# A change to a kernel

A Trainium2 kernel in Tile for eight cores. Each change is traced through the code before it is run; then its result is given, and at the end why.

## The inputs

From the reference program:

~~~python
kernel_name = 'mk_seq_postln_d1_jaxref_r4_d1227e'
~~~

The reference program's inputs, by name, type and shape, before any split over the cores:

~~~text
L0_attn_x: bfloat16 [4, 512, 512]
L0_attn_Wq: bfloat16 [512, 2048]
L0_attn_Wk: bfloat16 [512, 2048]
L0_attn_Wv: bfloat16 [512, 2048]
L0_attn_Wproj: bfloat16 [2048, 512]
L0_attn_q_rms_w: bfloat16 [128]
L0_attn_k_rms_w: bfloat16 [128]
L0_attn_subln_w: bfloat16 [128]
L0_ffn_w_router: bfloat16 [512, 8]
L0_ffn_w_fc: bfloat16 [8, 512, 512]
L0_ffn_w_proj: bfloat16 [8, 512, 512]
~~~

## The kernel

This version passes the check below.

~~~python
import math
import numpy as np
import concourse.bass as bass
from concourse import mybir
BF = mybir.dt.bfloat16
F32 = mybir.dt.float32
I32 = mybir.dt.int32
AF = mybir.ActivationFunctionType
ALU = mybir.AluOpType
AX = mybir.AxisListType
EPS = 1e-5
D = 128
NH = 8
NE = 8
SAFE_W = 34.0 / math.sqrt(D)
def input_shard_spec():
    return {
        "L0_attn_x": (("core_a", "core_b"), None, None),
        "L0_attn_Wq": (None, "hbm"),
        "L0_attn_Wk": (None, "hbm"),
        "L0_attn_Wv": (None, "hbm"),
        "L0_attn_Wproj": ("hbm", None),
    }
def _slope(h):
    return 2.0 ** (-0.5 * (h + 1))
def _groups(slot):
    if slot < 2:
        return [(j, j + 1, 128 * j + 64) for j in range(4)]
    return [(0, 2, 128), (2, 4, 384)]
def _bias_columns():
    cols = {}
    for h in range(4):
        for i in range(4):
            for (j0, j1, ref) in _groups(h):
                if j1 > i:
                    cols.setdefault((h, 128 * i - ref), len(cols))
    return cols
BCOLS = _bias_columns()
NB = len(BCOLS)
def _tables():
    import ml_dtypes
    p = np.arange(128, dtype=np.float64)
    t = np.zeros((8, 128, NB + 16 + 8), np.float32)
    for r in range(8):
        for (h, delta), c in BCOLS.items():
            t[r, :, c] = _slope(h + 8 * (r % 2)) * (p + delta)
        for i in range(4):
            for h in range(4, 8):
                f = np.exp(_slope(h + 8 * (r % 2)) * (p + 128 * i - 256)).astype(np.float32)
                t[r, :, NB + 4 * i + h - 4] = f.astype(ml_dtypes.bfloat16).astype(np.float32)
        for h in range(8):
            t[r, :, NB + 16 + h] = _slope(h + 8 * (r % 2))
    return t
def _const_matrices():
    c = np.zeros((128, 4, 128), np.float32)
    c[:, 0] = np.eye(128)
    for R in range(8):
        for q in range(16):
            for j in range(2):
                c[R * 16 + q, 1 + j, j * 64 + (R // 2) * 16 + q] = 1.0
    c[:, 3] = 1.0
    return c
def kernel(tc, ins, outs):
    nc = tc.nc
    import ml_dtypes
    x, Wq, Wk, Wv, Wp = (ins["L0_attn_" + n] for n in ("x", "Wq", "Wk", "Wv", "Wproj"))
    out = outs[0]
    nc.scalar.preload_act_table_set("natural_log_exp_and_others")
    pid = nc.sync.partition_id()
    cmat_d = nc.inline_tensor(_const_matrices().astype(ml_dtypes.bfloat16), name="cmat_d")
    tab_d = nc.inline_tensor(_tables(), name="tab_d")
    groups = [list(range(8))]
    with (
        tc.sbuf_pool(name="const", bufs=1) as cp,
        tc.sbuf_pool(name="wts", bufs=1) as wp,
        tc.sbuf_pool(name="work", bufs=2) as sp,
        tc.sbuf_pool(name="small", bufs=4) as sm,
        tc.psum_pool(name="ps", bufs=2) as ps,
    ):
        cm = cp.tile([128, 4, 128], BF, name="cm")
        xs = cp.tile([128, 4, 512], BF, name="xs")
        wqs = wp.tile([128, 4, 1024], BF, name="wqs")
        wks = wp.tile([128, 4, 1024], BF, name="wks")
        wvs = wp.tile([128, 4, 1024], BF, name="wvs")
        wps = wp.tile([128, 8, 512], BF, name="wps")
        rw = cp.tile([128, 3], BF, name="rw")
        rwb = cp.tile([128, 2, 128], BF, name="rwb")
        tab = cp.tile([128, NB + 24], F32, name="tab")
        xr = x[0].rearrange("(a p) c -> p a c", p=128)
        for i, n in enumerate(("q_rms_w", "k_rms_w")):
            nc.scalar.dma_start(out=rwb[:, i, :], in_=ins["L0_attn_" + n].rearrange("(o p) -> o p", o=1).broadcast_to([128, 128]))
        nc.sync.dma_start(out=xs[:, 0:2], in_=xr[:, 0:2])
        nc.scalar.dma_start(out=cm[:], in_=cmat_d[:])
        for i, n in enumerate(("q_rms_w", "k_rms_w", "subln_w")):
            nc.scalar.dma_start(out=rw[:, i : i + 1], in_=ins["L0_attn_" + n].rearrange("(p o) -> p o", o=1))
        def load(t, w, c0, c1):
            nc.sync.dma_start(out=t[:, :, c0:c1], in_=w.rearrange("(a p) c -> p a c", p=128)[:, :, c0:c1])
        load(wqs, Wq, 0, 256)
        load(wks, Wk, 0, 256)
        load(wvs, Wv, 0, 512)
        nc.sync.dma_start(out=tab[:], in_=tab_d[bass.ds(pid, 1)].rearrange("o p c -> (o p) c"))
        load(wqs, Wq, 256, 512)
        load(wks, Wk, 256, 512)
        load(wvs, Wv, 512, 1024)
        nc.sync.dma_start(out=xs[:, 2:4], in_=xr[:, 2:4])
        load(wqs, Wq, 512, 1024)
        load(wks, Wk, 512, 1024)
        nc.sync.dma_start(out=wps[:], in_=Wp.rearrange("(h p) c -> p h c", p=128))
        wr = cp.tile([128, 4, 8], BF, name="wr")
        nc.sync.dma_start(out=wr[:], in_=ins["L0_ffn_w_router"].rearrange("(a p) e -> p a e", p=128))
        wfc, wpj = [], []
        for e in range(NE):
            f = wp.tile([128, 4, 512], BF, name=f"wfc{e}")
            nc.sync.dma_start(out=f[:], in_=ins["L0_ffn_w_fc"][e].rearrange("(a p) d -> p a d", p=128))
            g = wp.tile([128, 4, 512], BF, name=f"wpj{e}")
            nc.sync.dma_start(out=g[:], in_=ins["L0_ffn_w_proj"][e].rearrange("(a p) d -> p a d", p=128))
            wfc.append(f)
            wpj.append(g)
        ident, msel, ones = cm[:, 0], (cm[:, 1], cm[:, 2]), cm[:, 3]
        wab = cp.tile([128, 128], F32, name="wab")
        nc.vector.tensor_mul(wab[:], rwb[:, 0], rwb[:, 1])
        wmx = cp.tile([128, 2], F32, name="wmx")
        nc.vector.tensor_reduce(wmx[:, 0:1], wab[:], AX.X, ALU.max, apply_absolute_value=True)
        safe = cp.tile([128, 1], F32, name="safe")
        nc.vector.tensor_scalar(safe[:], wmx[:, 0:1], SAFE_W, None, ALU.is_le)
        unsafe = cp.tile([1, 1], I32, name="unsafe")
        nc.vector.tensor_scalar(unsafe[:], wmx[0:1, 0:1], SAFE_W, None, ALU.is_gt)
        wqk0 = cp.tile([128, 1], F32, name="wqk0")
        nc.vector.scalar_tensor_tensor(wqk0[:], rw[:, 0:1], 1.0 / math.sqrt(D), rw[:, 1:2], ALU.mult, ALU.mult)
        wqk = cp.tile([128, 1], F32, name="wqk")
        nc.vector.tensor_mul(wqk[:], wqk0[:], safe[:])
        subw = cp.tile([128, 1], F32, name="subw")
        nc.vector.tensor_mul(subw[:], rw[:, 2:3], safe[:])
        iota8 = cp.tile([128, 8], F32, name="iota8")
        nc.gpsimd.iota(iota8[:], pattern=[[1, 8]], base=0, channel_multiplier=0, allow_small_or_imprecise_dtypes=True)
        xT = [cp.tile([128, 4, 256], BF, name=f"xT{p}") for p in range(2)]
        def xtrans(p):
            for cc_ in range(2):
                tp = ps.tile([128, 2, 2, 128], BF, name="tp", tag="S")
                for c in range(2):
                    for o in range(2):
                        nc.tensor.transpose(tp[:, c, o, :], xs[:, 2 * p + o, (2 * cc_ + c) * 128 : (2 * cc_ + c) * 128 + 128], ident)
                (nc.vector.tensor_copy if cc_ else nc.scalar.copy)(xT[p][:, 2 * cc_ : 2 * cc_ + 2, :], tp.rearrange("p c o t -> p c (o t)"))
        vx = cp.tile([128, 4, NH, 129], BF, name="vx")
        nc.gpsimd.memset(vx[:, :, 0:4, 128:129], 1.0)
        vfac = tab[:, NB : NB + 16].rearrange("p (i h) -> p i h", i=4)
        nc.gpsimd.tensor_copy(vx[:, :, 4:8, 128], vfac)
        khT = [cp.tile([128, 2, 512], BF, name=f"kh{u}") for u in range(4)]
        rkk = [cp.tile([128, 2, 4], F32, name=f"rk{u}") for u in range(4)]
        yT = [[cp.tile([128, 2, 256], BF, name=f"yT{p}{u}") for u in range(4)] for p in range(2)]
        everys = [cp.tile([128, 8, 512], BF, name=f"every{pc}") for pc in range(2)]
        st = {}
        def Q(n):
            p, u = divmod(n, 4)
            qp = ps.tile([128, 2, 256], F32, name="qp", tag="q", bufs=1)
            for o in range(2):
                for k in range(4):
                    nc.tensor.matmul(qp[:, o], wqs[:, k, (2 * u + o) * 128 : (2 * u + o) * 128 + 128], xT[p][:, k, :], start=k == 0, stop=k == 3)
            q2 = sp.tile([128, 2, 256], BF, name="q2")
            nc.scalar.activation(q2[:], qp[:], AF.Square)
            st["q", n] = qp, q2
        def K(n):
            p, u = divmod(n, 4)
            ts = slice(256 * p, 256 * p + 256)
            kp = ps.tile([128, 2, 256], F32, name="kp", tag="kv")
            for o in range(2):
                for k in range(4):
                    nc.tensor.matmul(kp[:, o], wks[:, k, (2 * u + o) * 128 : (2 * u + o) * 128 + 128], xT[p][:, k, :], start=k == 0, stop=k == 3)
            kh = khT[u][:, :, ts]
            (nc.vector.tensor_copy if p else nc.scalar.copy)(kh, kp[:])
            k2 = sp.tile([128, 2, 256], BF, name="k2")
            nc.vector.tensor_mul(k2[:], kh, kh)
            st["k", n] = k2
        def SS(n):
            qp, q2 = st.pop(("q", n))
            ss = ps.tile([128, 2, 256], F32, name="ss", tag="ss", bufs=1)
            nc.tensor.matmul(ss[:], ones, q2[:], start=True, stop=True)
            lq = sp.tile([128, 2, 256], F32, name="lq")
            nc.scalar.activation(lq[:], ss[:], AF.Ln, bias=EPS, scale=1.0 / D)
            rq = sp.tile([128, 2, 256], F32, name="rq")
            nc.scalar.activation(rq[:], lq[:], AF.Exp, scale=-0.5)
            qh = sp.tile([128, 2, 256], BF, name="qh")
            nc.vector.scalar_tensor_tensor(qh[:], qp[:], wqk[:], rq[:], ALU.mult, ALU.mult)
            st["qh", n] = qh
        def KS(n):
            p, u = divmod(n, 4)
            k2 = st.pop(("k", n))
            ks = ps.tile([128, 2, 2], F32, name="ks", tag="misc", bufs=1)
            for o in range(2):
                for i in range(2):
                    nc.tensor.matmul(ks[:, o, i : i + 1], k2[:, o, i * 128 : i * 128 + 128], ones[:, 0:1], start=True, stop=True)
            lk = sm.tile([128, 2, 2], F32, name="lk")
            nc.scalar.activation(lk[:], ks[:], AF.Ln, bias=EPS, scale=1.0 / D)
            nc.scalar.activation(rkk[u][:, :, 2 * p : 2 * p + 2], lk[:], AF.Exp, scale=-0.5)
        def V(p, g, o):
            i = 2 * p + o
            vp = ps.tile([128, 4, 128], F32, name="vp", tag="kv")
            for k in range(4):
                nc.tensor.matmul(vp[:], xT[p][:, k, o * 128 : o * 128 + 128], wvs[:, k, g * 512 : g * 512 + 512], start=k == 0, stop=k == 3)
            if g == 0:
                nc.vector.tensor_copy(vx[:, i, 0:4, 0:128], vp[:])
            else:
                nc.vector.tensor_tensor(vx[:, i, 4:8, 0:128], vp[:], vfac[:, i].unsqueeze(2).broadcast_to([128, 4, 128]), ALU.mult)
        def S(n, o, b):
            p, u = divmod(n, 4)
            h, qh = 2 * u + o, st["qh", n]
            sps = ps.tile([128, 2, 256], F32, name="sps", tag="S")
            pt = sp.tile([128, 2, 256], BF, name=f"pt{b}")
            diag = b == p
            for ii in range(2):
                i, f = 2 * b + ii, ii if diag else 0
                nc.tensor.matmul(sps[:, ii, 0 : 256 - 128 * f], khT[u][:, o, i * 128 : i * 128 + 128], qh[:, o, 128 * f : 256], start=True, stop=True)
            for ii in range(2):
                i, f = 2 * b + ii, ii if diag else 0
                w = 256 - 128 * f
                rk = rkk[u][:, o, i : i + 1]
                if h >= 4:
                    nc.scalar.activation(pt[:, ii, 0:w], sps[:, ii, 0:w], AF.Exp, scale=rk)
                else:
                    for (j0, j1, ref) in _groups(h):
                        a, e = max(j0, i, 2 * p), min(j1, 2 * p + 2)
                        if a >= e:
                            continue
                        col = BCOLS[(h, 128 * i - ref)]
                        sl = slice(128 * (a - 2 * p - f), 128 * (e - 2 * p - f))
                        nc.scalar.activation(pt[:, ii, sl], sps[:, ii, sl], AF.Exp, bias=tab[:, col : col + 1], scale=rk)
            if diag:
                nc.gpsimd.affine_select(out=pt[:, :, 0:128], in_=pt[:, :, 0:128], pattern=[[0, 2], [1, 128]], compare_op=ALU.is_ge, fill=0.0, base=0, channel_multiplier=-1)
            st["pt", n, o, b] = pt
        def PV(n, o):
            p, u = divmod(n, 4)
            h = 2 * u + o
            if o == 0:
                st["y1", n] = sp.tile([128, 2, 2, 128], BF, name="y1"), sm.tile([128, 4], F32, name="sq")
            y1, sq = st["y1", n]
            yp = ps.tile([128, 2, 129], F32, name="yp", tag="y", bufs=1)
            for jo in range(2):
                j = 2 * p + jo
                for i in range(j + 1):
                    f = i % 2 if i // 2 == p else 0
                    c0 = 128 * (jo - f)
                    nc.tensor.matmul(yp[:, jo, :], st["pt", n, o, i // 2][:, i % 2, c0 : c0 + 128], vx[:, i, h, :], start=i == 0, stop=i == j)
            rl = sm.tile([128, 2], F32, name="rl")
            nc.vector.reciprocal(rl[:], yp[:, :, 128])
            nc.vector.tensor_tensor(y1[:, o], yp[:, :, 0:128], rl[:].unsqueeze(2).broadcast_to([128, 2, 128]), ALU.mult)
            for jo in range(2):
                junk = sp.tile([128, 128], BF, name="junk")
                c = 2 * o + jo
                nc.vector.tensor_tensor_reduce(junk[:], y1[:, o, jo], y1[:, o, jo], 1.0, 0.0, ALU.mult, ALU.add, sq[:, c : c + 1])
        def N(n):
            y1, sq = st.pop(("y1", n))
            ly = sm.tile([128, 4], F32, name="ly")
            nc.scalar.activation(ly[:], sq[:], AF.Ln, bias=EPS, scale=1.0 / D)
            ry = sm.tile([128, 4], F32, name="ry")
            nc.scalar.activation(ry[:], ly[:], AF.Exp, scale=-0.5)
            yn = sp.tile([128, 4, 128], BF, name="yn")
            nc.gpsimd.tensor_tensor(yn[:], y1.rearrange("p o j d -> p (o j) d"), ry[:].unsqueeze(2).broadcast_to([128, 4, 128]), ALU.mult)
            st["yn", n] = yn
        def T(n):
            p, u = divmod(n, 4)
            yn = st.pop(("yn", n))
            tp = ps.tile([128, 512], BF, name="tp", tag="misc", bufs=1)
            for c in range(4):
                nc.tensor.transpose(tp[:, c * 128 : c * 128 + 128], yn[:, c, :], ident)
            nc.vector.tensor_scalar(yT[p][u].rearrange("p o t -> p (o t)"), tp[:], subw[:], None, ALU.mult)
        parts = [cp.tile([128, 2, 512], BF, name=f"part{pc}") for pc in range(2)]
        recvs = [cp.tile([128, 2, 512], BF, name=f"recv{pc}") for pc in range(2)]
        def PJ(pc, o):
            pp = ps.tile([128, 512], F32, name="pp", tag="kv")
            for h in range(NH):
                nc.tensor.matmul(pp[:], yT[pc][h // 2][:, h % 2, o * 128 : o * 128 + 128], wps[:, h, :], start=h == 0, stop=h == NH - 1)
            nc.vector.scalar_tensor_tensor(parts[pc][:, o, :], xs[:, 2 * pc + o, :], 0.5, pp[:], ALU.mult, ALU.add)
        def exchange(pc, between):
            recv = recvs[pc]
            with tc.collective(replica_groups=groups, shared_outs=[recv[:]], sems=1) as cc:
                inc = cc.remote_dma_broadcast_einops(recv[:], parts[pc][:], remote_sem=cc.sems[0], rearrange="R (S q) a f -> S (R q) a f")
                between()
                cc.wait_inc(cc.sems[0], inc, acquire=[recv[:]])
        x1f, wtok, x1Ts = {}, {}, {}
        def R1(pc):
            recv = recvs[pc]
            xp = ps.tile([128, 512], F32, name="xp", tag="y", bufs=1)
            for j in range(2):
                nc.tensor.matmul(xp[:], msel[j], recv[:, j, :], start=j == 0, stop=j == 1)
            x1 = cp.tile([128, 512], F32, name=f"x1_{pc}")
            x1b = sp.tile([128, 512], BF, name="x1b")
            layernorm(nc, sm, xp, [(nc.vector, x1b[:]), (nc.vector, x1[:])])
            x1f[pc] = x1
            st["x1b", pc] = x1b
        def R2(pc):
            x1b = st.pop(("x1b", pc))
            tp = ps.tile([128, 512], BF, name="tp", tag="misc", bufs=1)
            for c in range(4):
                nc.tensor.transpose(tp[:, c * 128 : c * 128 + 128], x1b[:, c * 128 : c * 128 + 128], ident)
            x1T = cp.tile([128, 4, 128], BF, name=f"x1T{pc}")
            nc.scalar.copy(x1T[:], tp.rearrange("p (c t) -> p c t", c=4))
            x1Ts[pc] = x1T
        def R3(pc):
            x1T = x1Ts[pc]
            lg = ps.tile([128, 8], F32, name="lg", tag="misc", bufs=1)
            for k in range(4):
                nc.tensor.matmul(lg[:], x1T[:, k], wr[:, k, :], start=k == 0, stop=k == 3)
            lgs = sm.tile([128, 8], F32, name="lgs")
            nc.vector.tensor_copy(lgs[:], lg[:])
            mx = sm.tile([128, 8], F32, name="mx")
            ix = sm.tile([128, 8], mybir.dt.uint32, name="ix")
            nc.vector.max_with_indices(mx[:], ix[:], lgs[:])
            ixf = sm.tile([128, 2], F32, name="ixf")
            nc.vector.tensor_copy(ixf[:], ix[:, 0:2])
            ed = sm.tile([128, 1], F32, name="ed")
            nc.vector.tensor_sub(ed[:], mx[:, 1:2], mx[:, 0:1])
            nc.scalar.activation(ed[:], ed[:], AF.Exp)
            p1 = sm.tile([128, 2], F32, name="p1")
            nc.vector.tensor_scalar(p1[:, 1:2], ed[:], 1.0, None, ALU.add)
            nc.vector.reciprocal(p1[:, 0:1], p1[:, 1:2])
            nc.vector.tensor_mul(p1[:, 1:2], p1[:, 0:1], ed[:])
            wa = sm.tile([128, 8], F32, name="wa")
            nc.vector.tensor_scalar(wa[:], iota8[:], ixf[:, 0:1], p1[:, 0:1], ALU.is_equal, ALU.mult)
            wb = sm.tile([128, 8], F32, name="wb")
            nc.vector.tensor_scalar(wb[:], iota8[:], ixf[:, 1:2], p1[:, 1:2], ALU.is_equal, ALU.mult)
            wt = cp.tile([128, 8], F32, name=f"wt{pc}")
            nc.vector.tensor_add(wt[:], wa[:], wb[:])
            wtok[pc] = wt
        def FC(pc, e):
            hp = ps.tile([128, 4, 128], F32, name="hp", tag="S")
            for d in range(4):
                for k in range(4):
                    nc.tensor.matmul(hp[:, d], wfc[e][:, k, d * 128 : d * 128 + 128], x1Ts[pc][:, k, :], start=k == 0, stop=k == 3)
            r = sp.tile([128, 4, 128], BF, name="r")
            nc.scalar.activation(r[:], hp[:], AF.Relu)
            hh = sp.tile([128, 4, 128], BF, name="hh")
            nc.vector.tensor_mul(hh[:], r[:], r[:])
            st["hh", pc, e] = hh
        def EP(pc, e):
            hh = st.pop(("hh", pc, e))
            yp = ps.tile([128, 512], F32, name="ype", tag="kv")
            for k in range(4):
                nc.tensor.matmul(yp[:], hh[:, k], wpj[e][:, k, :], start=k == 0, stop=k == 3)
            nc.vector.scalar_tensor_tensor(x1f[pc][:], yp[:], wtok[pc][:, e : e + 1], x1f[pc][:], ALU.mult, ALU.add)
        def LN2(pc):
            ob = cp.tile([128, 512], BF, name=f"ob{pc}")
            layernorm(nc, sm, x1f[pc], [(nc.vector, ob[:])])
            st["ob", pc] = ob
        def finish(pc, engs):
            ob, every = st["ob", pc], everys[pc]
            with tc.collective(replica_groups=groups, shared_outs=[every[:]], sems=1) as cc:
                inc = cc.remote_dma_broadcast_einops(every[:], ob[:], remote_sem=cc.sems[0], repeat="R p f -> S p R f")
                cc.wait_inc(cc.sems[0], inc, acquire=[every[:]])
            for j in range(2):
                a = 2 * pc + j
                for b in range(4):
                    engs[b % len(engs)].dma_start(
                        out=out[b, a * 128 : a * 128 + 128, :].rearrange("(r q) f -> q r f", q=16),
                        in_=every[j * 64 + b * 16 : j * 64 + b * 16 + 16],
                    )
        def slow_attention():
            slope = tab[:, NB + 16 : NB + 24]
            yS = everys[0]
            for h in range(NH):
                hs = slice(h * 128, h * 128 + 128)
                nrm = []
                for w, sc in ((wqs, wqk0[:]), (wks, 1.0)):
                    qp = ps.tile([128, 2, 256], F32, name="qp_s", tag="kv")
                    for p in range(2):
                        for k in range(4):
                            nc.tensor.matmul(qp[:, p], w[:, k, hs], xT[p][:, k, :], start=k == 0, stop=k == 3)
                    q2 = everys[1][:, 3]
                    nc.scalar.activation(q2, qp.rearrange("p a t -> p (a t)"), AF.Square)
                    ss = ps.tile([128, 512], F32, name="ss_s", tag="ss", bufs=1)
                    nc.tensor.matmul(ss[:], ones, q2, start=True, stop=True)
                    rq = sp.tile([128, 512], F32, name="rq_s", bufs=1)
                    nc.scalar.activation(rq[:], ss[:], AF.Ln, bias=EPS, scale=1.0 / D)
                    nc.scalar.activation(rq[:], rq[:], AF.Exp, scale=-0.5)
                    qn = sp.tile([128, 512], BF, name="qn_s")
                    nc.vector.scalar_tensor_tensor(qn[:], qp.rearrange("p a t -> p (a t)"), sc, rq[:], ALU.mult, ALU.mult)
                    nrm.append(qn)
                qn, kn = nrm
                vv = everys[1][:, 0].rearrange("p (i d) -> p i d", i=4)
                vp = ps.tile([128, 4, 128], F32, name="vp_s", tag="kv")
                for i in range(4):
                    for k in range(4):
                        nc.tensor.matmul(vp[:, i], xT[i // 2][:, k, (i % 2) * 128 : (i % 2) * 128 + 128], wvs[:, k, hs], start=k == 0, stop=k == 3)
                nc.vector.tensor_copy(vv, vp[:])
                tpy = ps.tile([128, 512], BF, name="tpy_s", tag="q", bufs=1)
                for j in range(4):
                    n = 128 * j + 128
                    sps = ps.tile([128, 512], F32, name="sps_s", tag="S")
                    nc.tensor.matmul(sps[:, 0:n], qn[:, j * 128 : j * 128 + 128], kn[:, 0:n], start=True, stop=True)
                    dm = sp.tile([128, 512], F32, name="dm_s", bufs=1)
                    nc.gpsimd.iota(dm[:], pattern=[[1, 512]], base=-128 * j, channel_multiplier=-1, allow_small_or_imprecise_dtypes=True)
                    sc = sp.tile([128, 512], F32, name="sc_s", bufs=1)
                    nc.vector.scalar_tensor_tensor(sc[:, 0:n], dm[:, 0:n], slope[:, h : h + 1], sps[:, 0:n], ALU.mult, ALU.add)
                    nc.gpsimd.affine_select(out=sc[:, 0:n], in_=sc[:, 0:n], pattern=[[-1, n]], compare_op=ALU.is_ge, fill=-1e30, base=128 * j, channel_multiplier=1)
                    m = sm.tile([128, 1], F32, name="m_s")
                    nc.vector.tensor_reduce(m[:], sc[:, 0:n], AX.X, ALU.max, negate=True)
                    l = sm.tile([128, 1], F32, name="l_s")
                    pr = everys[1][:, 1]
                    nc.scalar.activation(pr[:, 0:n], sc[:, 0:n], AF.Exp, bias=m[:], accum_out=l[:])
                    tp = ps.tile([128, 512], BF, name="tp_s", tag="misc", bufs=1)
                    for i in range(j + 1):
                        nc.tensor.transpose(tp[:, i * 128 : i * 128 + 128], pr[:, i * 128 : i * 128 + 128], ident)
                    pT = everys[1][:, 2]
                    nc.vector.tensor_copy(pT[:, 0:n], tp[:, 0:n])
                    yp = ps.tile([128, 128], F32, name="yp_s", tag="y", bufs=1)
                    for i in range(j + 1):
                        nc.tensor.matmul(yp[:], pT[:, i * 128 : i * 128 + 128], vv[:, i], start=i == 0, stop=i == j)
                    nc.vector.reciprocal(l[:], l[:])
                    y1 = sp.tile([128, 128], F32, name="y1_s", bufs=1)
                    nc.vector.tensor_scalar(y1[:], yp[:], l[:], None, ALU.mult)
                    s2 = sm.tile([128, 1], F32, name="s2_s")
                    yj = sp.tile([128, 128], BF, name="yj_s", bufs=1)
                    nc.scalar.activation(yj[:], y1[:], AF.Square, accum_out=s2[:])
                    nc.scalar.activation(s2[:], s2[:], AF.Ln, bias=EPS, scale=1.0 / D)
                    nc.scalar.activation(s2[:], s2[:], AF.Exp, scale=-0.5)
                    nc.vector.tensor_scalar(yj[:], y1[:], s2[:], None, ALU.mult)
                    nc.tensor.transpose(tpy[:, j * 128 : j * 128 + 128], yj[:], ident)
                nc.vector.tensor_scalar(yS[:, h], tpy[:], rw32[:], None, ALU.mult)
            for a in range(4):
                pp = ps.tile([128, 512], F32, name="pp_s", tag="kv")
                for h in range(NH):
                    nc.tensor.matmul(pp[:], yS[:, h, a * 128 : a * 128 + 128], wps[:, h, :], start=h == 0, stop=h == NH - 1)
                nc.vector.scalar_tensor_tensor(xs[:, a, :], pp[:], 2.0, xs[:, a, :], ALU.mult, ALU.add)
        rw32 = cp.tile([128, 1], F32, name="rw32")
        nc.vector.tensor_copy(rw32[:], rw[:, 2:3])
        xtrans(0)
        E = mybir.EngineType
        flag = nc.values_load(unsafe[0:1, 0:1], engines=[E.PE, E.Activation, E.DVE, E.Pool], min_val=0, max_val=1)
        with tc.If(flag > 0):
            xtrans(1)
            slow_attention()
        fill = {
            0: [lambda: V(0, 1, 0), lambda: xtrans(1)],
            1: [lambda: V(0, 1, 1)],
            2: [lambda: V(1, 0, 0)],
            3: [lambda: V(1, 0, 1)],
            4: [lambda: V(1, 1, 0), lambda: PJ(0, 0)],
            5: [lambda: PJ(0, 1), lambda: V(1, 1, 1)],
            6: [],
            7: [],
        }
        def slot(n):
            p = n // 4
            nxt = n + 1 < 8
            for b in range(p + 1):
                S(n, 0, b)
            if n:
                N(n - 1)
            if nxt:
                Q(n + 1)
            else:
                R2(0)
                R3(0)
                FC(0, 0)
            S(n, 1, 0)
            if nxt:
                K(n + 1)
                SS(n + 1)
            else:
                FC(0, 1)
            if p:
                S(n, 1, 1)
            PV(n, 0)
            if n:
                T(n - 1)
            for f in fill[n]:
                f()
            if nxt:
                KS(n + 1)
            else:
                EP(0, 0)
            PV(n, 1)
        with tc.manual_schedule():
            Q(0)
            K(0)
            SS(0)
            V(0, 0, 0)
            KS(0)
            V(0, 0, 1)
            for n in range(6):
                slot(n)
            exchange(0, lambda: slot(6))
            R1(0)
            slot(7)
            N(7)
            FC(0, 2)
            EP(0, 1)
            T(7)
            PJ(1, 0)
            PJ(1, 1)
            def moe0():
                for e in range(3, 6):
                    FC(0, e)
                    EP(0, e - 1)
            exchange(1, moe0)
            R1(1)
            FC(0, 6)
            EP(0, 5)
            R2(1)
            FC(0, 7)
            EP(0, 6)
            R3(1)
            FC(1, 0)
            EP(0, 7)
            LN2(0)
            FC(1, 1)
            EP(1, 0)
            finish(0, [nc.sync])
            for e in range(2, NE):
                FC(1, e)
                EP(1, e - 1)
            EP(1, NE - 1)
            LN2(1)
            finish(1, [nc.sync, nc.scalar])
def layernorm(nc, sm, src, dsts):
    st = sm.tile([128, 6], F32, name="st")
    nc.vector.bn_stats(st[:], src[:])
    mv = sm.tile([128, 2], F32, name="mv")
    nc.vector.bn_aggr(mv[:], st[:])
    lv = sm.tile([128, 1], F32, name="lv")
    nc.scalar.activation(lv[:], mv[:, 1:2], AF.Ln, bias=EPS)
    rv = sm.tile([128, 1], F32, name="rv")
    nc.scalar.activation(rv[:], lv[:], AF.Exp, scale=-0.5)
    for eng, dst in dsts:
        eng.tensor_scalar(dst, src[:], mv[:, 0:1], rv[:], ALU.subtract, ALU.mult)
~~~

## The check

Each version is built for the chip and then run in the instruction-level simulator with its race detector on. The run must end, and the outputs must be finite and agree with the reference within bounds. A version can fail by a data race, a semaphore race, a deadlock, NaN or inf, wrong values, a read of memory that it has not written, or a refusal by the build. The simulator fills memory that was never written with NaN and refuses most reads of bytes that still belong to an earlier tile. Tile gives a tile its slot at its first write; tiles of one tag take their slots in the order in which the code first writes them, while other ready work may be reordered; a deadlock over slots is found when the kernel is built.

## Change 1, to the kernel above

~~~diff
--- before.py
+++ after.py
@@ -52,13 +52,11 @@
             t[r, :, NB + 16 + h] = _slope(h + 8 * (r % 2))
     return t
 def _const_matrices():
-    c = np.zeros((128, 4, 128), np.float32)
-    c[:, 0] = np.eye(128)
+    c = np.zeros((128, 2, 128), np.float32)
     for R in range(8):
         for q in range(16):
             for j in range(2):
-                c[R * 16 + q, 1 + j, j * 64 + (R // 2) * 16 + q] = 1.0
-    c[:, 3] = 1.0
+                c[R * 16 + q, j, j * 64 + (R // 2) * 16 + q] = 1.0
     return c
 def kernel(tc, ins, outs):
     nc = tc.nc
@@ -77,22 +75,18 @@
         tc.sbuf_pool(name="small", bufs=4) as sm,
         tc.psum_pool(name="ps", bufs=2) as ps,
     ):
-        cm = cp.tile([128, 4, 128], BF, name="cm")
+        cm = cp.tile([128, 2, 128], BF, name="cm")
         xs = cp.tile([128, 4, 512], BF, name="xs")
         wqs = wp.tile([128, 4, 1024], BF, name="wqs")
         wks = wp.tile([128, 4, 1024], BF, name="wks")
         wvs = wp.tile([128, 4, 1024], BF, name="wvs")
         wps = wp.tile([128, 8, 512], BF, name="wps")
-        rw = cp.tile([128, 3], BF, name="rw")
-        rwb = cp.tile([128, 2, 128], BF, name="rwb")
+        rwb = cp.tile([128, 3, 128], BF, name="rwb")
         tab = cp.tile([128, NB + 24], F32, name="tab")
         xr = x[0].rearrange("(a p) c -> p a c", p=128)
-        for i, n in enumerate(("q_rms_w", "k_rms_w")):
-            nc.scalar.dma_start(out=rwb[:, i, :], in_=ins["L0_attn_" + n].rearrange("(o p) -> o p", o=1).broadcast_to([128, 128]))
         nc.sync.dma_start(out=xs[:, 0:2], in_=xr[:, 0:2])
-        nc.scalar.dma_start(out=cm[:], in_=cmat_d[:])
         for i, n in enumerate(("q_rms_w", "k_rms_w", "subln_w")):
-            nc.scalar.dma_start(out=rw[:, i : i + 1], in_=ins["L0_attn_" + n].rearrange("(p o) -> p o", o=1))
+            nc.gpsimd.dma_start(out=rwb[:, i, :], in_=ins["L0_attn_" + n].rearrange("(o p) -> o p", o=1).broadcast_to([128, 128]))
         def load(t, w, c0, c1):
             nc.sync.dma_start(out=t[:, :, c0:c1], in_=w.rearrange("(a p) c -> p a c", p=128)[:, :, c0:c1])
         load(wqs, Wq, 0, 256)
@@ -106,6 +100,7 @@
         load(wqs, Wq, 512, 1024)
         load(wks, Wk, 512, 1024)
         nc.sync.dma_start(out=wps[:], in_=Wp.rearrange("(h p) c -> p h c", p=128))
+        nc.sync.dma_start(out=cm[:], in_=cmat_d[:])
         wr = cp.tile([128, 4, 8], BF, name="wr")
         nc.sync.dma_start(out=wr[:], in_=ins["L0_ffn_w_router"].rearrange("(a p) e -> p a e", p=128))
         wfc, wpj = [], []
@@ -116,21 +111,29 @@
             nc.sync.dma_start(out=g[:], in_=ins["L0_ffn_w_proj"][e].rearrange("(a p) d -> p a d", p=128))
             wfc.append(f)
             wpj.append(g)
-        ident, msel, ones = cm[:, 0], (cm[:, 1], cm[:, 2]), cm[:, 3]
+        msel = (cm[:, 0], cm[:, 1])
+        onest = cp.tile([128, 128], BF, name="onest")
+        nc.gpsimd.memset(onest[:], 1.0)
+        identt = cp.tile([128, 128], BF, name="identt")
+        nc.gpsimd.affine_select(out=identt[:], in_=onest[:], pattern=[[1, 128]], compare_op=ALU.is_equal, fill=0.0, base=0, channel_multiplier=-1)
+        ident, ones = identt[:], onest[:]
         wab = cp.tile([128, 128], F32, name="wab")
         nc.vector.tensor_mul(wab[:], rwb[:, 0], rwb[:, 1])
-        wmx = cp.tile([128, 2], F32, name="wmx")
-        nc.vector.tensor_reduce(wmx[:, 0:1], wab[:], AX.X, ALU.max, apply_absolute_value=True)
+        wmx = cp.tile([128, 1], F32, name="wmx")
+        nc.vector.tensor_reduce(wmx[:], wab[:], AX.X, ALU.max, apply_absolute_value=True)
+        unsafe = cp.tile([1, 1], I32, name="unsafe")
+        nc.vector.tensor_scalar(unsafe[:], wmx[0:1, :], SAFE_W, None, ALU.is_gt)
         safe = cp.tile([128, 1], F32, name="safe")
-        nc.vector.tensor_scalar(safe[:], wmx[:, 0:1], SAFE_W, None, ALU.is_le)
-        unsafe = cp.tile([1, 1], I32, name="unsafe")
-        nc.vector.tensor_scalar(unsafe[:], wmx[0:1, 0:1], SAFE_W, None, ALU.is_gt)
+        nc.vector.tensor_scalar(safe[:], wmx[:], SAFE_W, None, ALU.is_le)
+        wjunk = cp.tile([128, 128], F32, name="wjunk")
         wqk0 = cp.tile([128, 1], F32, name="wqk0")
-        nc.vector.scalar_tensor_tensor(wqk0[:], rw[:, 0:1], 1.0 / math.sqrt(D), rw[:, 1:2], ALU.mult, ALU.mult)
+        nc.vector.tensor_tensor_reduce(wjunk[:], wab[:], ident, 1.0 / math.sqrt(D), 0.0, ALU.mult, ALU.add, wqk0[:])
+        subw0 = cp.tile([128, 1], F32, name="subw0")
+        nc.vector.tensor_tensor_reduce(wjunk[:], rwb[:, 2], ident, 1.0, 0.0, ALU.mult, ALU.add, subw0[:])
         wqk = cp.tile([128, 1], F32, name="wqk")
         nc.vector.tensor_mul(wqk[:], wqk0[:], safe[:])
         subw = cp.tile([128, 1], F32, name="subw")
-        nc.vector.tensor_mul(subw[:], rw[:, 2:3], safe[:])
+        nc.vector.tensor_mul(subw[:], subw0[:], safe[:])
         iota8 = cp.tile([128, 8], F32, name="iota8")
         nc.gpsimd.iota(iota8[:], pattern=[[1, 8]], base=0, channel_multiplier=0, allow_small_or_imprecise_dtypes=True)
         xT = [cp.tile([128, 4, 256], BF, name=f"xT{p}") for p in range(2)]
@@ -167,7 +170,7 @@
                 for k in range(4):
                     nc.tensor.matmul(kp[:, o], wks[:, k, (2 * u + o) * 128 : (2 * u + o) * 128 + 128], xT[p][:, k, :], start=k == 0, stop=k == 3)
             kh = khT[u][:, :, ts]
-            (nc.vector.tensor_copy if p else nc.scalar.copy)(kh, kp[:])
+            nc.vector.tensor_copy(kh, kp[:])
             k2 = sp.tile([128, 2, 256], BF, name="k2")
             nc.vector.tensor_mul(k2[:], kh, kh)
             st["k", n] = k2
@@ -185,7 +188,7 @@
         def KS(n):
             p, u = divmod(n, 4)
             k2 = st.pop(("k", n))
-            ks = ps.tile([128, 2, 2], F32, name="ks", tag="misc", bufs=1)
+            ks = ps.tile([128, 2, 2], F32, name="ks", tag="ss", bufs=1)
             for o in range(2):
                 for i in range(2):
                     nc.tensor.matmul(ks[:, o, i : i + 1], k2[:, o, i * 128 : i * 128 + 128], ones[:, 0:1], start=True, stop=True)
@@ -198,7 +201,7 @@
             for k in range(4):
                 nc.tensor.matmul(vp[:], xT[p][:, k, o * 128 : o * 128 + 128], wvs[:, k, g * 512 : g * 512 + 512], start=k == 0, stop=k == 3)
             if g == 0:
-                nc.vector.tensor_copy(vx[:, i, 0:4, 0:128], vp[:])
+                (nc.vector.tensor_copy if p else nc.scalar.copy)(vx[:, i, 0:4, 0:128], vp[:])
             else:
                 nc.vector.tensor_tensor(vx[:, i, 4:8, 0:128], vp[:], vfac[:, i].unsqueeze(2).broadcast_to([128, 4, 128]), ALU.mult)
         def S(n, o, b):
@@ -356,8 +359,8 @@
         def slow_attention():
             slope = tab[:, NB + 16 : NB + 24]
             yS = everys[0]
-            for h in range(NH):
-                hs = slice(h * 128, h * 128 + 128)
+            with tc.For_i(0, NH, 1) as h:
+                hs = bass.ds(h * 128, 128)
                 nrm = []
                 for w, sc in ((wqs, wqk0[:]), (wks, 1.0)):
                     qp = ps.tile([128, 2, 256], F32, name="qp_s", tag="kv")
@@ -389,7 +392,7 @@
                     dm = sp.tile([128, 512], F32, name="dm_s", bufs=1)
                     nc.gpsimd.iota(dm[:], pattern=[[1, 512]], base=-128 * j, channel_multiplier=-1, allow_small_or_imprecise_dtypes=True)
                     sc = sp.tile([128, 512], F32, name="sc_s", bufs=1)
-                    nc.vector.scalar_tensor_tensor(sc[:, 0:n], dm[:, 0:n], slope[:, h : h + 1], sps[:, 0:n], ALU.mult, ALU.add)
+                    nc.vector.scalar_tensor_tensor(sc[:, 0:n], dm[:, 0:n], slope[:, bass.ds(h, 1)], sps[:, 0:n], ALU.mult, ALU.add)
                     nc.gpsimd.affine_select(out=sc[:, 0:n], in_=sc[:, 0:n], pattern=[[-1, n]], compare_op=ALU.is_ge, fill=-1e30, base=128 * j, channel_multiplier=1)
                     m = sm.tile([128, 1], F32, name="m_s")
                     nc.vector.tensor_reduce(m[:], sc[:, 0:n], AX.X, ALU.max, negate=True)
@@ -414,17 +417,15 @@
                     nc.scalar.activation(s2[:], s2[:], AF.Exp, scale=-0.5)
                     nc.vector.tensor_scalar(yj[:], y1[:], s2[:], None, ALU.mult)
                     nc.tensor.transpose(tpy[:, j * 128 : j * 128 + 128], yj[:], ident)
-                nc.vector.tensor_scalar(yS[:, h], tpy[:], rw32[:], None, ALU.mult)
+                nc.vector.tensor_scalar(yS[:, bass.ds(h, 1)].rearrange("p o t -> p (o t)"), tpy[:], subw0[:], None, ALU.mult)
             for a in range(4):
                 pp = ps.tile([128, 512], F32, name="pp_s", tag="kv")
                 for h in range(NH):
                     nc.tensor.matmul(pp[:], yS[:, h, a * 128 : a * 128 + 128], wps[:, h, :], start=h == 0, stop=h == NH - 1)
                 nc.vector.scalar_tensor_tensor(xs[:, a, :], pp[:], 2.0, xs[:, a, :], ALU.mult, ALU.add)
-        rw32 = cp.tile([128, 1], F32, name="rw32")
-        nc.vector.tensor_copy(rw32[:], rw[:, 2:3])
         xtrans(0)
         E = mybir.EngineType
-        flag = nc.values_load(unsafe[0:1, 0:1], engines=[E.PE, E.Activation, E.DVE, E.Pool], min_val=0, max_val=1)
+        flag = nc.values_load(unsafe[0:1, 0:1], skip_runtime_bounds_check_because="only compared with 0")
         with tc.If(flag > 0):
             xtrans(1)
             slow_attention()
@@ -433,42 +434,46 @@
             1: [lambda: V(0, 1, 1)],
             2: [lambda: V(1, 0, 0)],
             3: [lambda: V(1, 0, 1)],
-            4: [lambda: V(1, 1, 0), lambda: PJ(0, 0)],
-            5: [lambda: PJ(0, 1), lambda: V(1, 1, 1)],
+            4: [lambda: V(1, 1, 0), lambda: V(1, 1, 1)],
+            5: [lambda: PJ(0, 0), lambda: PJ(0, 1)],
             6: [],
             7: [],
         }
         def slot(n):
             p = n // 4
-            nxt = n + 1 < 8
             for b in range(p + 1):
                 S(n, 0, b)
+            Q(n + 1)
+            if n:
+                PV(n - 1, 1)
+            K(n + 1)
+            SS(n + 1)
             if n:
                 N(n - 1)
-            if nxt:
-                Q(n + 1)
-            else:
-                R2(0)
-                R3(0)
-                FC(0, 0)
             S(n, 1, 0)
-            if nxt:
-                K(n + 1)
-                SS(n + 1)
-            else:
-                FC(0, 1)
+            PV(n, 0)
+            for f in fill[n]:
+                f()
             if p:
                 S(n, 1, 1)
-            PV(n, 0)
+            KS(n + 1)
             if n:
                 T(n - 1)
-            for f in fill[n]:
-                f()
-            if nxt:
-                KS(n + 1)
-            else:
-                EP(0, 0)
-            PV(n, 1)
+        def last_slot():
+            S(7, 0, 0)
+            S(7, 0, 1)
+            R2(0)
+            PV(6, 1)
+            R3(0)
+            FC(0, 0)
+            S(7, 1, 0)
+            N(6)
+            PV(7, 0)
+            S(7, 1, 1)
+            FC(0, 1)
+            T(6)
+            EP(0, 0)
+            PV(7, 1)
         with tc.manual_schedule():
             Q(0)
             K(0)
@@ -480,7 +485,7 @@
                 slot(n)
             exchange(0, lambda: slot(6))
             R1(0)
-            slot(7)
+            last_slot()
             N(7)
             FC(0, 2)
             EP(0, 1)
~~~

### Trace

1. Hunks in diff order.
 - `_const_matrices`: 4 blocks become 2; the selectors move to indices 0 and 1.
 - Loads: `cm` is [128,2,128] and loaded after `wps`; `rw` goes; `rwb` gains a third row and loads on gpsimd.
 - `onest`, `identt`, `wjunk` and `subw0` are new; `wqk0` and `subw0` come from `tensor_tensor_reduce`.
 - `K` copies on vector; `ks` moves from tag "misc" to "ss"; `V` with g=0, p=0 copies on scalar.
 - `slow_attention`: a `tc.For_i` over heads with `bass.ds` slices; `rw32` becomes `subw0`.
 - `values_load` loses its engine list and its bounds.
 - `fill` 4 and 5 swap jobs; `slot` delays `PV(n-1,1)` into the next slot; `last_slot` replaces `slot(7)`.

2. Constants. Does any reader still use an old index? `msel = (cm[:, 0], cm[:, 1])` matches `c[R * 16 + q, j, ...]`, and the DRAM constant is (128,2,128). `R1` is the only reader of `msel`, long after the load. `ident, ones` are now on-chip tiles. All indices agree.

3. Identity. `affine_select(out=identt, in_=onest, pattern=[[1, 128]], base=0, channel_multiplier=-1, is_equal, fill=0.0)` evaluates f - p: at p=0 it keeps f=0, at p=64 f=64, at p=127 f=127. Every other element becomes 0. All of `onest` is set first by the memset. Both run on GpSimd, core k reads only partitions it wrote, and Tile tracks the dependency besides. `identt` is fully written.

4. Weights. `rwb[:, i, :]` holds the vector along the free axis on every partition. Is the diagonal sum the per-partition weight? `wab[p,f] = qw[f]*kw[f]`; times identity, scaled by 1/sqrt(D) and summed, it gives qw[p]*kw[p]/sqrt(D), the old `wqk0`. `subw0[p]` is subln[p]. Arguments follow the order in `PV`; the accumulators are fp32. `wjunk` is written twice on one engine and never read. No `rw` read remains: `wqk0`, `subw` and the slow path all changed. The values match.

5. The gpsimd loads go from a BF16 vector to a BF16 tile, so no cast arises. The Trainium skill says GpSimd may issue plain DMAs, and a broadcast source may repeat.

6. Space. Const pool in bytes: cm 512, xs 4096, rwb 768, tab 160 (NB=16), wab 512, wjunk 512, onest 256, identt 256, eight small tiles 256, xT 4096, vx 8256, khT 8192, rkk 128, yT 8192, everys 16384, parts 4096, recvs 4096, x1 4096, x1T 2048, ob 2048, wr and wt 128: 69088. Weights 24576+8192+65536 = 98304. Work: 14592 times 2 = 29184, plus the slow tiles at 8960. Small: 20 tags × 4 × 32 = 2560. Total 208096, against about 208 KiB usable by the Trainium skill's SBUF page. It fits with about 4,700 left.

7. PSUM: S 2, q 1, kv 2, ss 1, misc 1, y 1 make 8 banks, unchanged. `ks` shares "ss": `SS(n+1)` writes `ss`, Ln reads it, then `KS(n+1)` writes `ks`, Ln reads it, and the next `SS` follows. At the start it is SS(0), KS(0), SS(1), KS(1). Each release is emitted before the next first write, so one slot suffices.

8. Delayed `PV`. Does `pt0` (2 slots) get overwritten before `PV(n-1,1)`? Order: S(0,0,0) slot A, S(0,1,0) slot B, PV(0,0) reads A; slot 1: S(1,0,0) takes A, PV(0,1) reads B, then S(1,1,0) takes B. For `pt1` in slot 5: S(5,0,1) takes the slot of S(4,0,1), already read by PV(4,0); PV(4,1) reads the other; S(5,1,1) comes later. At the end, S(7,0,0) and S(7,0,1) replace the (6,0) pair, PV(6,1) reads the (6,1) pair, then S(7,1,0) and S(7,1,1) take those. No circular wait appears.

9. Other rotating tiles. `qh` has 2: `SS(n+1)` replaces qh n-1, whose last `S` was in slot n-1. `q` has 1: Q(n+1) waits for the vector read in SS(n), emitted a slot earlier. `y1` for n-1 is finished by PV(n-1,1) and read by N(n-1) before T(n-1). Tag "y": PV(6,0), `xp` in R1(0), PV(6,1), PV(7,0), PV(7,1), each evacuated before the next. `hh` has 2: FC(0,0), FC(0,1), EP(0,0), FC(0,2), EP(0,1). All close.

10. Operand readiness. Slot 0 needs `vx` rows 0 and 1 for heads 0-3: V(0,0,0) and V(0,0,1) precede it. Heads 4-7, from PV(2,0), have V(0,1,0) and V(0,1,1) in fills 0 and 1. K(4) in slot 3 reads `xT[1]` from fill 0. PV(4,0) needs V(1,0,0) and V(1,0,1), fills 2 and 3. PV(6,0) needs V(1,1,*), now fill 4. PJ(0,*) in fill 5 needs T(3), in slot 4. PJ(1,*) follows T(7). EP(0,0) follows R3(0) and FC(0,0). Nothing is read early.

11. Does S(7,...) lose its inputs now that `last_slot` lacks Q and K? Slot 6 issues Q(7), K(7), SS(7), KS(7) before R1(0). Python keys also exist: ("y1",6) is made by PV(6,0), popped by N(6) after PV(6,1).

12. Slow path. With `h` a loop value, `hs = bass.ds(h * 128, 128)` slices `wqs`, `wks` and `wvs`: h=0 gives 0-127, h=3 384-511, h=7 896-1023, inside 1024. `slope[:, bass.ds(h, 1)]` stays [128,1]; `yS[:, bass.ds(h, 1)]` rearranged is [128,512], matching `tpy`. The later `for h in range(NH)` rebinds `h` after the loop. All body tiles are first written in the body.

13. A loop's back edge is an all-engine barrier; would an engine skip the If? Before, four engines loaded the flag; now the default is used, and every engine a loop needs is expected to have it. The printed lines do not show that default. `flag > 0` sees only 0 or 1.

14. Engine swaps: ScalarE and VectorE both read PSUM and write SBUF; `vx` columns 0:128 and the ones column are disjoint. Legal.

15. Weighed: no order, value or slot fault found. The riskiest new access is PV(n-1,1) reading `pt` a slot late, closed by S(n,1,0) being issued after it. What remains is the builder's handling of the dynamic loop inside the If. The forecast is that the version passes.

Verdict before the run: it passes the check (chance of passing: 78 in 100).

### Result

The version passed the check.

## Why change 1 passed

A near version read memory that it had not written, or went out of bounds:

~~~text
concourse.bass_interp.WorkerFailure: Worker process crashed during simulation: 1 (exit code 1), 2 (exit code 1), 3 (exit code 1), 4 (exit code 1), 5 (exit code 1), 6 (exit code 1), 7 (exit code 1), 8 (exit code 1)
Worker 1 raised RuntimeError: Attempt to read data for sbuf tensor yT03_209 (id: 57) accessed memory that's uninitialized
(The other workers' errors are in this exception's `raised`, and on stderr.)
~~~

From that version to this one:

~~~diff
--- before.py
+++ after.py
@@ -435,6 +435,6 @@
             2: [lambda: V(1, 0, 0)],
             3: [lambda: V(1, 0, 1)],
-            4: [lambda: V(1, 1, 0), lambda: PJ(0, 0)],
-            5: [lambda: PJ(0, 1), lambda: V(1, 1, 1)],
+            4: [lambda: V(1, 1, 0), lambda: V(1, 1, 1)],
+            5: [lambda: PJ(0, 0), lambda: PJ(0, 1)],
             6: [],
             7: [],
~~~

The easiest place to break was `PJ(0, 0)` against `T(3)`. `PJ(0, o)` multiplies `yT[0][h // 2]` for all eight heads, so heads 6 and 7 read `yT[0][3]`, the tile named `yT03`. Its only writer is `T(3)`, called as `T(n - 1)` in slot 4.

Change 1 moves that call. Formerly `T(n - 1)` preceded `for f in fill[n]`, so `PJ(0, 0)` in fill 4 followed its writer. Now the fills run first, then `S(n, 1, 1)`, `KS(n + 1)` and `T(n - 1)`.

The near version has this new slot order but leaves `lambda: PJ(0, 0)` in fill 4, ahead of `T(3)`. The message names `yT03` as uninitialized, and its diff to this version alters only fills 4 and 5. The passing line is `5: [lambda: PJ(0, 0), lambda: PJ(0, 1)]`: both projections come a slot after `T(3)`. `V(1, 1, 1)`, moved to fill 4, still precedes `PV(6, 0)`, the first reader of its heads.

The deciding rule comes from the code and the message: a dependency can only point to a write traced earlier, so a read placed before its writer has nothing to wait for.

On a chip. No chip run of this version is shown, and a pass in the simulator leaves that open.

The trace in hindsight. The forecast was right. Step 10 decided it: "PJ(0,*) in fill 5 needs T(3), in slot 4", with the correct conclusion. It did not remark that `T` had moved behind the fills, which is why fill 4 would no longer do, and step 15 ranked the late `pt` read above it. The recount agrees with step 6: 69088 + 98304 + 29184 + 8960 + 2560 = 208096, leaving about 4,700, and with the eight banks of step 7. Step 13 rested on a guess, "every engine a loop needs is expected to have it"; the default of `values_load` is not printed. The pass settles that the build accepts the loop inside the If; it does not show that the slow arm ran.

To carry over. When a slot function is reordered so that a producer call such as `T(n - 1)` moves behind the fill jobs, check every fill job that reads its output, by position inside the slot and not by slot number alone.
